# A change to a kernel

A Trainium2 kernel in raw Bass. Each change is traced through the code before it is run; then its result is given, and at the end why.

## The inputs

From the reference program:

~~~python
kernel_name = 'mk_adaln_attn_ffn_d2_seqx_r4_b45e8d'
~~~

The reference program's inputs, by name, type and shape:

~~~text
x: float32 [4, 512, 256]
cond_64: float32 [4, 64]
fside_16xSxS_0: float32 [16, 512, 512]
mask_BxS_bf1: bool [4, 512]
mask_BxS_bk0: bool [4, 512]
L0_cond_g_norm: float32 [256]
L0_cond_Wq: float32 [256, 1024]
L0_cond_Wkv: float32 [256, 128]
L0_cond_q_scale: float32 [64]
L0_cond_k_scale: float32 [64]
L0_cond_null_attn_bias: float32 [16]
L0_cond_w0: float32 [1, 256]
L0_cond_b0: float32 [256]
L0_cond_g0: float32 [256]
L0_cond_w1: float32 [256, 256]
L0_cond_b1: float32 [256]
L0_cond_g1: float32 [256]
L0_cond_w2: float32 [256, 16]
L0_cond_b2: float32 [16]
L0_cond_Wout: float32 [1024, 256]
L0_cond_g_out: float32 [256]
L0_attn_wq: float32 [256, 256]
L0_attn_wk: float32 [256, 256]
L0_attn_wv: float32 [256, 256]
L0_attn_wo: float32 [256, 256]
L0_cond2_wt: float32 [8, 256]
L0_cond2_wg: float32 [8, 64]
L0_cond2_w_gate: float32 [8, 256, 128]
L0_cond2_w_up: float32 [8, 256, 128]
L0_cond2_w_down: float32 [8, 128, 256]
L0_cond2_sw_gate: float32 [256, 256]
L0_cond2_sw_up: float32 [256, 256]
L0_cond2_sw_down: float32 [256, 256]
L0_ffn_w1_w: float32 [1024, 256]
L0_ffn_w1_s: float32 [1024]
L0_ffn_w2_w: float32 [1024, 256]
L0_ffn_w2_s: float32 [1024]
L0_ffn_h1_w: float32 [1024, 1024]
L0_ffn_h1_s: float32 [1024]
L0_ffn_h2_w: float32 [1024, 1024]
L0_ffn_h2_s: float32 [1024]
L0_ffn_w3_w: float32 [256, 1024]
L0_ffn_w3_s: float32 [256]
L1_cond_g_in: float32 [256]
L1_cond_null_attn_bias: float32 [16]
L1_cond_Wq: float32 [256, 1024]
L1_cond_Wkv: float32 [256, 128]
L1_cond_Wo: float32 [1024, 256]
L1_cond_g_out: float32 [256]
L1_attn_wq: float32 [256, 256]
L1_attn_bq: float32 [256]
L1_attn_wk: float32 [256, 256]
L1_attn_bk: float32 [256]
L1_attn_wv: float32 [256, 256]
L1_attn_bv: float32 [256]
L1_attn_wo: float32 [256, 256]
L1_attn_bo: float32 [256]
L1_cond2_wt: float32 [8, 256]
L1_cond2_wg: float32 [8, 64]
L1_cond2_w_gate: float32 [8, 256, 128]
L1_cond2_w_up: float32 [8, 256, 128]
L1_cond2_w_down: float32 [8, 128, 256]
L1_cond2_sw_gate: float32 [256, 256]
L1_cond2_sw_up: float32 [256, 256]
L1_cond2_sw_down: float32 [256, 256]
L1_ffn_attention_mask: float32 [4, 1, 1024, 1024]
L1_ffn_position_ids: int32 [4, 1024]
L1_ffn_router_w: float32 [256, 1]
L1_ffn_router_b: float32 [1]
L1_ffn_wq: float32 [256, 256]
L1_ffn_wk: float32 [256, 256]
L1_ffn_wv: float32 [256, 256]
L1_ffn_wo: float32 [256, 256]
L1_ffn_w1: float32 [256, 1024]
L1_ffn_w2: float32 [1024, 256]
L1_ffn_ln1: float32 [256]
L1_ffn_ln2: float32 [256]
~~~

## The kernel

This version passes the check below. Parts that the changes do not touch are left out, as marked.

~~~python
from contextlib import ExitStack
import numpy as np
import concourse.bass as bass
from concourse import mybir
ALU = mybir.AluOpType
ACT = mybir.ActivationFunctionType
AX = mybir.AxisListType
F32 = mybir.dt.float32
BF16 = mybir.dt.bfloat16
U8 = mybir.dt.uint8
F32R = mybir.dt.float32r
I32 = mybir.dt.int32
P = 128
B = 4
S = 512
NT = S // P
D = 256
# ... lines 18 to 43 left out
        self.banks, self.at = banks, {}
# ... lines 45 to 48 left out
        self.at[item] = (k, turn)
# ... lines 50 to 56 left out
    def emptied(self, item):
        return self.free[self.at[item][0]]
# ... lines 59 to 65 left out
    def wait_emptied(self, engine, item):
        k, turn = self.at[item]
        engine.wait_ge(self.free[k], turn + 1)
def ln_rows(dve, link, src, st, mv, ve, var_ready, std_ready, n_std, rstd, tiles):
    for t in range(tiles):
        ins = dve.bn_stats(st[:, t, :], src(t))
    link(ins)
    for t in range(tiles):
        ins = dve.bn_aggr(mv[:, t, :], st[:, t, :])
# ... lines 75 to 82 left out
def cond_tiles(nc, ctx, layer):
# ... lines 84 to 86 left out
    else:
        room = {"gate": sb("gate", [P, DC, NX, EW]), "up": sb("up", [P, DC, NX, EW]), "down": sb("down", [P, NX, D])}
        flat = {n: room[n][:, :, :, :].rearrange("p c e m -> p (c e m)") for n in ("gate", "up")}
        down = room["down"][:, :, :].rearrange("p e d -> p (e d)")
# ... lines 91 to 98 left out
        "sc": sb("sc", [P, 4]), "qr": sb("qr", [P, 2, DH]),
# ... lines 100 to 107 left out
    for half in range(2):
# ... lines 109 to 131 left out
    for half in range(2):
# ... lines 133 to 142 left out
        ins = dve.tensor_reduce(w["wn"][:, c, :].rearrange("p (j c) -> p j c", j=4)[:, :, 2 * s:2 * s + 2],
                                prod[:, 512 * s:512 * s + 512].rearrange("p (j e d) -> p j e d", j=4, d=DH), AX.X, ALU.add)
# ... lines 145 to 156 left out
    r.update(w1=take(1, DC, D), w2=take(1, DC, H), tab=take(1, NPOS)[0:H], b2=take(1, 1)[0:H])
    r.update(st=take(1, NP, 6), mv=take(1, NP, 2), ve=take(1, NP), rstd=take(1, NP))
    r.update(xst=take(1, B * NT, 6), xve=take(1, B * NT), square=take(1, DH))
    r.update(prod0=take(2, INNER), prod1=take(2, INNER), selectors=take(2, MC, P))
# ... lines 161 to 167 left out
def cond_attention(nc, env, w, layer, later=None, gated=None):
    L0 = layer == 0
    X, PS, ident, a, hTs = env["X"], env["PS"], env["ident"], env["dram"], env["hTs"]
    U = MC * NT
    N = B * U
    with ExitStack() as ctx:
        sb = lambda n, s, d=F32: ctx.enter_context(nc.sbuf_tensor(f"cb{layer}_" + n, s, d))
        sm = Sems(ctx, nc, COND_SEMS + (TABLE_SEMS if L0 else ""))
# ... lines 176 to 190 left out
        if L0:
            sc = sb("sc", [P, 3, 2, S])
# ... lines 193 to 207 left out
        def at(v):
            b, u = divmod(v, U)
            return b, u, u // NT, u % NT
# ... lines 211 to 213 left out
        def tensor_program(pe):
# ... lines 215 to 264 left out
            def turn_rows(item, count):
                bank = ring.put(pe, item)
                pe.wait_ge(sm["ca_rd"], count)
# ... lines 268 to 471 left out
        def vector_program(dve):
# ... lines 473 to 482 left out
            def keys_values(b):
# ... lines 484 to 488 left out
                if L0:
                    link(dve.tensor_tensor(k2[:, :, :], k, k, ALU.mult))
                    dve.tensor_reduce(ks[:, :], k2[:, :, :], AX.X, ALU.add).then_inc(sm["ca_ks"], 1)
# ... lines 492 to 539 left out
            def turn_rows(item, count):
                bank = ring.take(dve, item)
                dve.tensor_copy(rh[:, :], PS[:, bank, :]).then_inc(sm["ca_rh"], 1)
                dve.wait_ge(sm["ca_rh"], count)
# ... lines 544 to 651 left out
            def null_key_square():
# ... lines 653 to 656 left out
                dve.tensor_reduce(w["sc"][:, 1:2], r["square"], AX.X, ALU.add).then_inc(sm["cw_sum"], 1)
            def null_key():
                dve.wait_ge(sm["cw_root"], 1)
                link(dve.tensor_scalar(w["sc"][:, 2:3], w["sc"][:, 2:3], 1e-12, None, ALU.max))
# ... lines 661 to 851 left out
        def scalar_program(act):
# ... lines 853 to 917 left out
            if L0:
# ... lines 919 to 924 left out
                act.activation(w["sc"][:, 2:3], w["sc"][:, 1:2], ACT.Sqrt).then_inc(sm["cw_root"], 1)
# ... lines 926 to 1089 left out
def gated_attention(nc, env, w):
    X, PS, ident, hTs = env["X"], env["PS"], env["ident"], env["hTs"]
    UNITS = 2 * NT
    LAST = UNITS * GROUPS
    with ExitStack() as ctx:
        sb = lambda n, s, d=F32: ctx.enter_context(nc.sbuf_tensor("gb_" + n, s, d))
        sm = Sems(ctx, nc, GATED_SEMS)
# ... lines 1097 to 1320 left out
        def vector_program(dve):
# ... lines 1322 to 1339 left out
            def gates(b):
# ... lines 1341 to 1348 left out
                dve.tensor_reduce(gdiag[:, :], gd[:, :, :], AX.X, ALU.add).then_inc(sm["gt_gd"], 1)
# ... lines 1350 to 1369 left out
            def maxima(n):
# ... lines 1371 to 1375 left out
                dve.tensor_reduce(negated, bmax[:, n % 2], AX.X, ALU.max, negate=True).then_inc(sm["gt_nm"], 1)
# ... lines 1377 to 1623 left out
NE = 8
# ... lines 1625 to 1630 left out
def expert_tiles(nc, ctx, layer, room):
    sb = lambda n, s, d=F32: ctx.enter_context(nc.sbuf_tensor(f"ex{layer}_" + n, s, d))
    if room is None:
        room = {"gate": sb("gate", [P, DC, NX, EW]), "up": sb("up", [P, DC, NX, EW]), "down": sb("down", [P, NX, D])}
    return {**room, "wt": sb("wt", [P, DC, NE]), "wg": sb("wg", [G, NE]), "cond": sb("cond", [G, B]),
            "first": sb("first", [P, NE]), "rows": sb("rows", [P, NE, P]), "row_of": sb("row_of", [CR, NE, P], F32R)}
def load_experts(sp, a, w, sm, layer):
# ... lines 1638 to 1648 left out
    sp.dma_start(w["down"][:, 0:NE, :], a[pre + "w_down"].rearrange("e m h -> m e h")).then_inc(sm["ex_wd"], 16)
# ... lines 1650 to 1653 left out
    sp.dma_start(w["down"][:, NE:NX, :], a[pre + "sw_down"].rearrange("(e m) h -> m e h", m=EW)).then_inc(sm["ex_shared"], 16)
# ... lines 1655 to 1669 left out
               "m_full0 m_free0 y_full0 y_free0 z_full0 z_free0 ")
FFN_SEMS = "ff_in ff_h1in ff_h2in ff_w3in ff_x cw_in cw_chain cw_vnb cw_done st_D st_H st_S st_S3 st_T1 st_T2 st_T3 st_T4 "
HS = S // 2
KH = FC // 2
CHOICE_SEMS = ("rc_mask rc_pos rc_rep rc_S rc_chain m_full1 m_free1 l_full0 l_full1 l_full2 l_full3 l_free0 l_free1 l_free2 "
               "l_free3 rb_ang rb_sin rb_zero rb_chain rb_ss rb_std rb_hn rb_rope rb_sub rb_exp rb_proc rb_sum rb_row rb_store ")
KSEL = S // 8
R = KSEL - 1
HD = AD // 2
AV = AD + 1
YW = D + 1 + 2 * HD
LM = 1024
def expert_layer(nc, env, layer, wr, sel, later=None, out=None):
    L0 = layer == 0
    X, PS, ident, a = env["X"], env["PS"], env["ident"], env["dram"]
    with ExitStack() as ctx:
        sb = lambda n, s, d=F32: ctx.enter_context(nc.sbuf_tensor(f"eb{layer}_" + n, s, d))
        sm = Sems(ctx, nc, EXPERT_SEMS + (FFN_SEMS if L0 else CHOICE_SEMS))
# ... lines 1688 to 1690 left out
        lg, sc, pri, s1, s2, sc2 = (sb(n, [P, NT, NE]) for n in ("lg", "sc", "pri", "s1", "s2", "sc2"))
# ... lines 1692 to 1706 left out
        else:
# ... lines 1708 to 1713 left out
            xs, ms, ST, Y, rest = sel["xs"], sel["ms"], sel["ST"], sel["Y"], sel["rest"]
# ... lines 1715 to 1722 left out
            g, x2, pc = sb("g", [P, FC * R]), sb("x2", [R, D]), sb("pc", [R, D])
        gates, ups, spreads = Ring(sm, "g", (2, 3) if L0 else (2,)), Ring(sm, "u", (4, 5)), Ring(sm, "s", (6,))
# ... lines 1725 to 1730 stand in the diff
                def turn_x(b, c):
                    bank = mixed.put(pe, ("x", b, c))
                    for t in range(NT):
                        ins = pe.transpose(PS[:, bank, t * P:t * P + P], X[:, b * NT + t, c * P:c * P + P], ident)
# ... lines 1735 to 1756 left out
                def into(b, e):
                    if b == 0 and e in (0, 2, NE):
                        name, count = {0: ("ex_first", 4), 2: ("ex_more", 4), NE: ("ex_shared", 5)}[e]
                        pe.wait_ge(sm[name], 16 * count)
# ... lines 1761 to 1777 left out
                def down(b, e):
                    if e == 0:
                        ya.put(pe, ("down", b))
                        yb.put(pe, ("down", b))
# ... lines 1782 to 1787 left out
                    for c, ring in enumerate((ya, yb)):
                        ins = pe.matmul(PS[:, c, :], w["down"][:, e, c * P:c * P + P], hx[:, e % 2, :], start=(e == 0),
                                        stop=(e == NX - 1))
                        if e == NX - 1:
                            ins.then_inc(ring.filled(("down", b)), 1)
                    if e < NX - 1:
                        ins.then_inc(sm["ex_down"], 1)
                def feed_forward(b):
                    ya.wait_emptied(pe, ("down", b))
                    yb.wait_emptied(pe, ("down", b))
# ... lines 1798 to 1824 left out
                    ins.then_inc(yb.filled(("out", b)), 1)
# ... lines 1826 to 1833 left out
                    ins.then_inc(ya.filled(("out", b)), 1)
# ... lines 1835 to 1891 left out
                def null_values():
# ... lines 1893 to 1895 left out
                        ins = pe.matmul(PS[0:H, bank, 0:D], later["vnb"][:, m * H:m * H + H], later["wo"][:, m, :],
                                        start=(m == 0), stop=(m == MC - 1))
                    ins.then_inc(mixed.filled("vw"), 1)
                def rows(b, half):
                    bank = mixed.put(pe, ("rows", b, half))
                    for e in range(2):
                        t = 2 * half + e
                        for c in range(DC):
                            ins = pe.transpose(PS[:, bank, e * D + c * P:e * D + c * P + P], yT[:, c, t * P:t * P + P], ident)
                    ins.then_inc(mixed.filled(("rows", b, half)), 1)
                def token_weights(b):
                    bank = mixed.put(pe, ("wb", b))
                    ya.wait_emptied(pe, ("down", b))
                    yb.wait_emptied(pe, ("down", b))
                    if b == 0:
                        pe.wait_ge(sm["rc_rep"], 1)
                    for c in range(DC):
                        ins = pe.matmul(PS[:, bank, :], rrep[:, c, :], yT[:, c, :], start=(c == 0), stop=(c == DC - 1))
                    ins.then_inc(mixed.filled(("wb", b)), 1)
                def chosen_rows(b):
                    bank = mixed.put(pe, ("xs", b))
                    pe.wait_ge(sm["rc_S"], b + 1)
                    if b == 0:
                        pe.wait_ge(sm["rb_sin"], 1)
                    mixed.wait_emptied(pe, ("rows", b, 0))
                    mixed.wait_emptied(pe, ("rows", b, 1))
                    for t in range(NT):
                        ins = pe.matmul(PS[0:KSEL, bank, 0:YW], hot[:, t, :], Y[:, b * NT + t, :], start=(t == 0),
                                        stop=(t == NT - 1))
                    ins.then_inc(mixed.filled(("xs", b)), 1)
                def mask_columns(b):
                    bank = mixed.put(pe, ("A", b))
                    pe.wait_ge(sm["rc_mask"], 16 * (b + 1))
                    for kt in range(NT):
                        for t in range(NT):
                            ins = pe.matmul(PS[:, bank, kt * R:kt * R + R], M[:, t, kt * P:kt * P + P], hot[:, t, 0:R],
                                            start=(t == 0), stop=(t == NT - 1))
                    ins.then_inc(mixed.filled(("A", b)), 1)
                def turn_choice(b):
                    bank = mixed.put(pe, ("ST", b))
                    for t in range(NT):
                        ins = pe.transpose(PS[0:R, bank, t * P:t * P + P], hot[:, t, 0:R], ident)
                    ins.then_inc(mixed.filled(("ST", b)), 1)
                def chosen_mask(b):
                    bank = mixed.put(pe, ("ms", b))
                    mixed.wait_emptied(pe, ("A", b))
                    for kt in range(NT):
                        ins = pe.matmul(PS[0:R, bank, 0:R], A[:, kt, :], hot[:, kt, 0:R], start=(kt == 0), stop=(kt == NT - 1))
# ... lines 1944 to 1950 stand in the diff
                        if q == 0:
# ... lines 1952 to 1955 left out
                def queries_keys(ring, q):
                    bank = ring.put(pe, ("qk", q))
                    at(("T", q, 0)).wait_emptied(pe, ("T", q, 0))
                    for k, name in enumerate(("wq", "wk")):
                        for c in range(DC):
                            ins = pe.matmul(PS[0:R, bank, k * D:k * D + D], hnT[:, 0, c * R:c * R + R], wr[name][:, c, :],
                                            start=(c == 0), stop=(c == DC - 1))
                    ins.then_inc(ring.filled(("qk", q)), 1)
                def token_values(ring, q):
                    bank = ring.put(pe, ("v", q))
                    for c in range(DC):
                        ins = pe.matmul(PS[0:R, bank, 0:D], hnT[:, 0, c * R:c * R + R], wr["wv"][:, c, :], start=(c == 0),
                                        stop=(c == DC - 1))
                    ins.then_inc(ring.filled(("v", q)), 1)
                def turn_queries(ring, q):
                    bank = ring.put(pe, ("qkT", q))
                    pe.wait_ge(sm["rb_rope"], q + 1)
                    for i in range(2 * HC):
                        ins = pe.transpose(PS[:, bank, i * R:i * R + R],
                                           qp[:, HC * i:HC * i + HC, :].rearrange("p h d -> p (h d)"), ident[0:R, 0:R])
                    ins.then_inc(ring.filled(("qkT", q)), 1)
                def token_scores(ring, q, pair):
# ... lines 1978 to 1988 left out
                def turn_probabilities(ring, q):
                    for half in range(2):
                        bank = ring.put(pe, ("pT", q, half))
                        if half == 0:
                            pe.wait_ge(sm["rb_exp"], q + 1)
                        for i in range(8):
                            ins = pe.transpose(PS[0:R, bank, i * R:i * R + R], sT[:, 8 * half + i, :], ident[0:R, 0:R])
                        ins.then_inc(ring.filled(("pT", q, half)), 1)
                def mix_values(ring, q):
                    bank = ring.put(pe, ("av", q))
                    at(("v", q)).wait_emptied(pe, ("v", q))
                    if q == 0:
                        pe.wait_ge(sm["rb_zero"], 1)
# ... lines 2002 to 2007 left out
                def turn_mixed(ring, q):
                    bank = ring.put(pe, ("oT", q))
                    at(("av", q)).wait_emptied(pe, ("av", q))
                    for c in range(DC):
                        ins = pe.transpose(PS[:, bank, c * R:c * R + R], o[:, c * P:c * P + P], ident[0:R, 0:R])
                    ins.then_inc(ring.filled(("oT", q)), 1)
                def token_out(ring, q):
                    bank = ring.put(pe, ("wo", q))
                    at(("oT", q)).wait_emptied(pe, ("oT", q))
                    for c in range(DC):
                        ins = pe.matmul(PS[0:R, bank, 0:D], oT[:, c * R:c * R + R], wr["wo"][:, c, :], start=(c == 0),
                                        stop=(c == DC - 1))
                    ins.then_inc(ring.filled(("wo", q)), 1)
                def hidden(ring, q):
                    bank = ring.put(pe, ("h1", q))
                    at(("T", q, 1)).wait_emptied(pe, ("T", q, 1))
                    for m in range(FC):
                        for c in range(DC):
                            ins = pe.matmul(PS[:, bank, m * R:m * R + R], wr["w1"][:, c, m * P:m * P + P],
                                            hnT[:, 1, c * R:c * R + R], start=(c == 0), stop=(c == DC - 1))
                    ins.then_inc(ring.filled(("h1", q)), 1)
                def processed(ring, q):
                    bank = ring.put(pe, ("h2", q))
                    at(("h1", q)).wait_emptied(pe, ("h1", q))
                    for m in range(FC):
                        ins = pe.matmul(PS[0:R, bank, 0:D], g[:, m * R:m * R + R], wr["w2"][:, m, :], start=(m == 0),
                                        stop=(m == FC - 1))
                    ins.then_inc(ring.filled(("h2", q)), 1)
                def back_to_rows(ring, q):
                    for half in range(2):
                        bank = ring.put(pe, ("sc", q, half))
                        if half == 0:
                            pe.wait_ge(sm["rb_proc"], q + 1)
# ... lines 2041 to 2045 left out
                        ins.then_inc(ring.filled(("sc", q, half)), 1)
# ... lines 2047 to 2051 left out
                for b in range(B if L0 else 0):
                    for e in range(NX + 2):
# ... lines 2054 to 2059 left out
                        if e >= 2:
                            down(b, e - 2)
# ... lines 2062 to 2068 left out
                for b in range(0 if L0 else B):
                    more, q = b + 1 < B, b - 2
                    for e in range(NX):
                        into(b, e)
                        if e == 0 and b:
                            down(b - 1, NX - 2)
                            if b > 1:
                                chosen_mask(b - 2)
# ... lines 2077 to 2080 left out
                        if e == 1 and b:
                            down(b - 1, NX - 1)
                        if b > 1:
                            if e == 0:
                                turn_normed(mixed, q, 0)
                            elif e == 1:
                                queries_keys(mixed, q)
                                token_values(mixed, q)
                            elif e == 3:
                                token_scores(mixed, q, 0)
                            elif e == 5:
                                turn_probabilities(mixed, q)
                            elif e == 6:
                                mix_values(mixed, q)
                            elif e == 7:
                                turn_mixed(mixed, q)
                        if b and e == 2:
                            token_weights(b - 1)
# ... lines 2099 to 2101 left out
                        elif b and e == 8:
                            chosen_rows(b - 1)
                        elif b and e == 9:
                            mask_columns(b - 1)
                            turn_choice(b - 1)
                        if e >= 2:
                            down(b, e - 2)
# ... lines 2109 to 2112 left out
                        if b > 1:
                            if e == 2:
                                turn_queries(mixed, q)
                            elif e == 3:
# ... lines 2117 to 2123 stand in the diff
                                hidden(mixed, q - 1)
                            elif e == 5:
                                processed(mixed, q - 1)
                            elif e == 7:
# ... lines 2128 to 2169 stand in the diff
                    back_to_rows(late, 3)
            def vector_program(dve):
                link = Chain(dve, sm["ex_chain"])
                choose = None if L0 else Chain(dve, sm["rc_chain"])
                tok = None if L0 else Chain(dve, sm["rb_chain"])
# ... lines 2175 to 2183 left out
                def route_start(b):
# ... lines 2185 to 2189 left out
                    link(dve.tensor_reduce(mx[:, :], lg[:, :, :], AX.X, ALU.max))
                    dve.tensor_tensor(lg[:, :, :], lg[:, :, :], wide(mx), ALU.subtract).then_inc(sm["ex_ready"], 1)
                def pick(scores, top, chosen):
                    link(dve.tensor_reduce(top[:, :], scores[:, :, :], AX.X, ALU.max))
                    link(dve.tensor_tensor(pri[:, :, :], scores[:, :, :], wide(top), ALU.is_equal))
                    link(dve.tensor_tensor(pri[:, :, :], pri[:, :, :], first, ALU.mult))
                    link(dve.tensor_reduce(pm[:, :], pri[:, :, :], AX.X, ALU.max))
                    link(dve.tensor_tensor(chosen[:, :, :], pri[:, :, :], wide(pm), ALU.is_equal))
                def route_first(b):
                    dve.wait_ge(sm["ex_exp"], b + 1)
                    link(dve.tensor_reduce(su[:, :], lg[:, :, :], AX.X, ALU.add))
                    link(dve.reciprocal(su[:, :], su[:, :]))
                    link(dve.tensor_tensor(sc[:, :, :], lg[:, :, :], wide(su), ALU.mult))
                    pick(sc, m1, s1)
                def route_second(b):
                    link(dve.tensor_scalar(sc2[:, :, :], s1[:, :, :], -1.0, 1.0, ALU.mult, ALU.add))
                    link(dve.tensor_tensor(sc2[:, :, :], sc2[:, :, :], sc[:, :, :], ALU.mult))
                    link(dve.tensor_tensor(sc2[:, :, :], sc2[:, :, :], s1[:, :, :], ALU.subtract))
                    pick(sc2, m2, s2)
                def route_end(b):
# ... lines 2210 to 2213 left out
                    link(dve.tensor_tensor(s1[:, :, :], s1[:, :, :], sc[:, :, :], ALU.mult))
# ... lines 2215 to 2238 left out
                def copy_y(b):
                    bank = ya.take(dve, ("down", b))
                    dve.tensor_copy(yT[:, 0, :], PS[:, bank, :]).then_inc(ya.emptied(("down", b)), 1)
# ... lines 2242 to 2335 left out
                def add_out(b, i):
                    half, ring = ((1, yb), (0, ya))[i]
# ... lines 2338 to 2346 left out
                    xv = X[:, b * NT + 2 * half:b * NT + 2 * half + 2, :]
                    dve.tensor_tensor(xv, xv, ot[:, :, :], ALU.add).then_inc(sm["ff_x"], 1)
                def token_weights(b):
                    bank = mixed.take(dve, ("wb", b))
# ... lines 2351 to 2356 stand in the diff
                def count(b, t):
                    for n, (op, other, total) in enumerate(((ALU.is_gt, wr["ones"][:, :], gt),
                                                            (ALU.is_equal, wr["before"][:, t, :], eq))):
                        ins = dve.scalar_tensor_tensor(out=junk[:, n, :], in0=wb[:, :], scalar=wc[:, t:t + 1], in1=other,
                                                       op0=op, op1=ALU.mult, accum_out=total[:, t:t + 1])
                    choose(ins)
                def choice(b):
                    choose(dve.tensor_tensor(rank[:, :], gt[:, :], eq[:, :], ALU.add))
                    dve.tensor_copy(Y[:, b * NT:b * NT + NT, D], wc[:, :])
                    dve.tensor_tensor(hot[:, :, :], wr["ranks"][:, :].unsqueeze(1).to_broadcast([P, NT, KSEL]),
                                      rank[:, :].unsqueeze(2).to_broadcast([P, NT, KSEL]),
                                      ALU.is_equal).then_inc(sm["rc_S"], 1)
                def chosen_rows(b):
                    bank = mixed.take(dve, ("xs", b))
                    dve.tensor_copy(xs[:, b, :], PS[0:KSEL, bank, 0:YW]).then_inc(mixed.emptied(("xs", b)), 1)
                    mixed.wait_emptied(dve, ("xs", b))
                def angles():
# ... lines 2374 to 2376 left out
                    tok(dve.tensor_copy(posf[:, :], pi[:, :, :].rearrange("p b t -> p (b t)")))
                    tok(dve.tensor_tensor(f[:, :, :], posf[:, :].unsqueeze(2).to_broadcast([P, B * NT, HD]),
                                          wr["inv"][:, :].unsqueeze(1).to_broadcast([P, B * NT, HD]), ALU.mult))
                    tok(dve.tensor_scalar(n[:, :, :], f[:, :, :], 1 / TWO_PI, MAGIC, ALU.mult, ALU.add))
                    tok(dve.tensor_scalar(n[:, :, :], n[:, :, :], MAGIC, None, ALU.subtract))
                    tok(dve.scalar_tensor_tensor(out=r[:, :, :], in0=n[:, :, :], scalar=-TP_HIGH, in1=f[:, :, :], op0=ALU.mult,
                                                 op1=ALU.add))
                    tok(dve.scalar_tensor_tensor(out=r[:, :, :], in0=n[:, :, :], scalar=-TP_LOW, in1=r[:, :, :], op0=ALU.mult,
                                                 op1=ALU.add))
                    tok(dve.tensor_scalar(rc[:, :, :], r[:, :, :], float(np.pi / 2), None, ALU.add))
                    tok(dve.tensor_scalar(n[:, :, :], rc[:, :, :], PI_F, -TWO_PI, ALU.is_gt, ALU.mult))
                    tok(dve.tensor_tensor(rc[:, :, :], rc[:, :, :], n[:, :, :], ALU.add))
                    dve.tensor_scalar(r[:, :, :], r[:, :, :], PI_F, -PI_F, ALU.min, ALU.max)
                    dve.tensor_scalar(rc[:, :, :], rc[:, :, :], PI_F, -PI_F, ALU.min, ALU.max).then_inc(sm["rb_ang"], 1)
                    dve.memset(V[:, :, AD], 1.0)
# ... lines 2392 to 2404 stand in the diff
                def turn_normed(q, k):
                    item = ("T", q, k)
                    bank = at(item).take(dve, item)
                    if k == 0:
                        dve.tensor_tensor(rest[:, q * NT:q * NT + NT], Y[:, q * NT:q * NT + NT, D],
                                          PS[:, bank, DC * R:DC * R + 1].to_broadcast([P, NT]), ALU.is_le)
                    for c in range(DC):
                        ins = dve.tensor_scalar(hnT[:, k, c * R:c * R + R], PS[:, bank, c * R:c * R + R],
                                                wr["ln2" if k else "ln1"][:, c:c + 1], None, ALU.mult)
                    ins.then_inc(at(item).emptied(item), 1)
                def rope(q):
# ... lines 2416 to 2426 left out
                    if q == 0:
                        dve.wait_ge(sm["rb_zero"], 1)
                    dve.tensor_tensor(qp[:, :, 0:HD], ta[:, 0], tb[:, 0], ALU.subtract)
                    dve.tensor_tensor(qp[:, :, HD:AD], ta[:, 1], tb[:, 1], ALU.add).then_inc(sm["rb_rope"], 1)
                def token_scores(q):
# ... lines 2432 to 2441 left out
                    tok(dve.tensor_reduce(mxs[:, :], sT[:, :, :], AX.X, ALU.max))
                    dve.tensor_tensor(sT[:, :, :], sT[:, :, :], mxs[:, :].unsqueeze(2).to_broadcast([R, H, R]),
                                      ALU.subtract).then_inc(sm["rb_sub"], 1)
                def mix_values(q):
# ... lines 2446 to 2448 left out
                    tok(dve.reciprocal(rden[:, :], inside[:, :, AD]))
# ... lines 2450 to 2452 left out
                def token_out(q):
                    item = ("wo", q)
                    bank = at(item).take(dve, item)
                    dve.tensor_tensor(x1[:, q % 2, :], PS[0:R, bank, 0:D], xs[0:R, q, 0:D],
                                      ALU.add).then_inc(at(item).emptied(item), 1)
                    at(item).wait_emptied(dve, item)
                def processed(q):
                    item = ("h2", q)
                    bank = at(item).take(dve, item)
# ... lines 2462 to 2483 stand in the diff
                dve.tensor_copy(w["row_of"][:, :, :], w["rows"][0:CR, :, :]).then_inc(sm["ex_rowof"], 1)
# ... lines 2485 to 2527 left out
                for b in range(0 if L0 else B):
                    more, q = b + 1 < B, b - 2
                    for e in range(NX):
# ... lines 2531 to 2537 left out
                        if b > 1 and e == 0:
                            turn_normed(q, 0)
                        if b and e == 1:
# ... lines 2541 to 2546 stand in the diff
                            token_scores(q)
                        elif b > 1 and e == 6:
                            mix_values(q)
# ... lines 2550 to 2555 stand in the diff
                        if b and e == 7:
                            choice(b - 1)
                        elif b and e == 8:
                            chosen_rows(b - 1)
# ... lines 2560 to 2566 left out
                        if b > 1 and e == 8:
                            token_out(q)
                            rms(q, 1)
                        if b and e == 9:
                            rms(b - 1, 0)
                        if b > 1 and e == 9:
# ... lines 2573 to 2613 stand in the diff
                def copy_x(b):
                    bank = mixed.take(act, ("x", b, 0))
# ... lines 2616 to 2624 left out
                def copy_y(b):
                    bank = yb.take(act, ("down", b))
                    act.activation(yT[:, 1, :], PS[:, bank, :], ACT.Copy).then_inc(yb.emptied(("down", b)), 1)
# ... lines 2628 to 2657 left out
                def copy_rows(b, half):
                    bank = mixed.take(act, ("rows", b, half))
                    act.activation(Y[:, b * NT + 2 * half:b * NT + 2 * half + 2, 0:D],
                                   PS[:, bank, :].rearrange("p (t d) -> p t d", d=D),
                                   ACT.Copy).then_inc(mixed.emptied(("rows", b, half)), 1)
                def mask_columns(b):
                    bank = mixed.take(act, ("A", b))
                    act.activation(A[:, :, :], PS[:, bank, 0:NT * R].rearrange("p (t r) -> p t r", t=NT),
                                   ACT.Copy).then_inc(mixed.emptied(("A", b)), 1)
                def turn_choice(b):
                    bank = mixed.take(act, ("ST", b))
                    act.activation(ST[:, b, :], PS[0:R, bank, :], ACT.Copy).then_inc(mixed.emptied(("ST", b)), 1)
                def chosen_mask(b):
                    bank = mixed.take(act, ("ms", b))
                    act.activation(ms[:, b, :], PS[0:R, bank, 0:R], ACT.Copy).then_inc(mixed.emptied(("ms", b)), 1)
                def angles():
                    act.wait_ge(sm["rb_ang"], 1)
# ... lines 2675 to 2681 stand in the diff
                    item = ("v", q)
                    bank = at(item).take(act, item)
                    act.activation(V[:, :, 0:AD], PS[0:R, bank, 0:D].rearrange("p (h d) -> p h d", d=AD),
                                   ACT.Copy).then_inc(at(item).emptied(item), 1)
                def turn_queries(q):
                    item = ("qkT", q)
                    bank = at(item).take(act, item)
                    act.activation(qkT[:, :, :, :].rearrange("p k c r -> p (k c r)"), PS[:, bank, 0:2 * HC * R],
                                   ACT.Copy).then_inc(at(item).emptied(item), 1)
                def token_exponential(q):
                    act.wait_ge(sm["rb_sub"], q + 1)
                    act.activation(sT[:, :, :], sT[:, :, :], ACT.Exp).then_inc(sm["rb_exp"], 1)
                def turn_probabilities(q):
                    for half in range(2):
                        item = ("pT", q, half)
                        bank = at(item).take(act, item)
                        act.activation(pT[:, 8 * half:8 * half + 8, :].rearrange("p h r -> p (h r)"), PS[0:R, bank, 0:8 * R],
                                       ACT.Copy).then_inc(at(item).emptied(item), 1)
                def turn_mixed(q):
                    item = ("oT", q)
                    bank = at(item).take(act, item)
                    act.activation(oT[:, :], PS[:, bank, 0:DC * R], ACT.Copy).then_inc(at(item).emptied(item), 1)
                def hidden(q):
                    item = ("h1", q)
                    bank = at(item).take(act, item)
                    act.activation(g[:, :], PS[:, bank, 0:FC * R], ACT.Gelu_apprx_tanh).then_inc(at(item).emptied(item), 1)
# ... lines 2708 to 2724 left out
                for b in range(0 if L0 else B):
                    more, q = b + 1 < B, b - 2
                    for e in range(NX):
                        gate_copy(b, e)
                        if b > 1 and e == 0:
                            chosen_mask(b - 2)
# ... lines 2731 to 2735 left out
                        if b > 1:
                            if e == 1:
                                token_values(q)
                            elif e == 2:
                                turn_queries(q)
                            elif e == 4:
                                token_exponential(q)
                            elif e == 5:
                                turn_probabilities(q)
                            elif e == 7:
                                turn_mixed(q)
                        if b > 2 and e == 4:
                            hidden(q - 1)
# ... lines 2749 to 2754 left out
                        if b > 1 and e == 9:
                            root(q, 1)
                        if b and e == 9:
                            mask_columns(b - 1)
                            turn_choice(b - 1)
                            root(b - 1, 0)
# ... lines 2761 to 2784 stand in the diff
            def pool_program(pool):
                for step in (1, 2):
# ... lines 2787 to 2805 left out
            def sync_program(sp):
                load_experts(sp, a, w, sm, layer)
                if L0:
                    load_ffn(sp, a, wf, sm)
                    ya.wait_filled(sp, ("down", B - 1))
                    yb.wait_filled(sp, ("down", B - 1))
                    load_cond(sp, a, later, tmp, sm)
                else:
# ... lines 2814 to 2819 left out
                        sp.dma_start(M[:, :, :], a["L1_ffn_attention_mask"][b * LM:b * LM + S, 0:S]
                                     .rearrange("(t p) k -> p t k", p=P)).then_inc(sm["rc_mask"], 16)
# ... lines 2822 to 2828 stand in the diff
                    sp.wait_ge(sm["rb_store"], 16 * 2 * B)
            block.tensor(tensor_program)
# ... lines 2831 to 2858 left out
def chunked_attention(nc, env, w):
    X, PS, ident, hTs = env["X"], env["PS"], env["ident"], env["hTs"]
    N = B * NT
    VW = 32
    with ExitStack() as ctx:
        sb = lambda n, s, d=F32: ctx.enter_context(nc.sbuf_tensor("cd_" + n, s, d))
        sm = Sems(ctx, nc, CHUNKED_SEMS)
# ... lines 2866 to 2873 left out
        sc, pr, pt = sb("sc", [P, 2, HC, 4 * P]), sb("pr", [P, 2, HC, 4 * P]), sb("pt", [P, 4, S])
# ... lines 2875 to 2877 left out
        mixed = Ring(sm, "cc_m", (6, 7))
        bt = lambda s: divmod(s, NT)
        with nc.Block() as block:
# ... lines 2881 to 3179 left out
            def _(act):
# ... lines 3181 to 3189 left out
                def exponential(s):
                    act.wait_ge(sm["cc_sub"], s + 1)
                    act.activation(pr[:, s % 2], sc[:, s % 2], ACT.Exp).then_inc(sm["cc_exp"], 1)
# ... lines 3193 to 3224 left out
    w.update(w1=sb("w1", [P, DC, DF]), w2=sb("w2", [P, FC, D]), ln1=sb("ln1", [P, DC]), ln2=sb("ln2", [P, DC]),
             router=sb("router", [P, DC]), router_b=sb("router_b", [P, 1]), ones=sb("ones", [P, S]),
             before=sb("before", [P, NT, S]), ranks=sb("ranks", [P, KSEL]), inv=sb("inv", [P, HD]),
             last=sb("last", [KSEL, P]))
# ... lines 3229 to 3231 left out
    sm = w["loaded"]
# ... lines 3233 to 3250 left out
def program(nc, a, out):
    with ExitStack() as ctx:
        sb = lambda n, s, d=F32: ctx.enter_context(nc.sbuf_tensor(n, s, d))
        env = {"dram": a, "loads": Sems(ctx, nc, "rw_in kw_in gw_in")}
        env["PS"] = ctx.enter_context(nc.psum_tensor("PS", [P, 8, 512], F32))
        env["X"] = sb("X", [P, B * NT, D])
        env["rel"] = nc.dram_tensor("rel_table", [H, NPOS], F32).ap()
        cI, cCm = sb("ident", [P, P]), sb("causal", [P, P])
        env.update(ident=cI[:, :], head_of=sb("head_of", [P, SETS, 32]), causal=cCm[:, :])
        with ExitStack() as hctx:
            env["hTs"] = hctx.enter_context(nc.sbuf_tensor("hTs", [P, B * DC, S], F32))
# ... lines 3262 to 3266 left out
        with ExitStack() as hctx:
            w = cond_tiles(nc, hctx, 1)
            expert_layer(nc, env, 0, None, None, w)
            env["hTs"] = hctx.enter_context(nc.sbuf_tensor("hTs1", [P, B * DC, S], F32))
# ... lines 3271 to 3276 left out
                   "Y": sb("sel_Y", [P, B * NT, YW]), "rest": sb("sel_rest", [P, B * NT])}
# ... lines 3278 to 3284 left out
    half, col, s, m = p // DH, np.arange(32), np.arange(SETS), np.arange(MC)
# ... lines 3286 to 3297 left out
    at, ag, an = p // 32, p // NB % HC, p % NB
# ... lines 3299 to 3359 left out
~~~

## The check

Each version is built for the chip and then run in the instruction-level simulator with its race detector on. The run must end, and the outputs must be finite and agree with the reference within bounds. A version can fail by a data race, a semaphore race, a deadlock, NaN or inf, wrong values, a read of memory that it has not written, or a refusal by the build. The simulator fills memory that was never written with NaN and refuses most reads of bytes that still belong to an earlier tile.

## Change 1, to the kernel above

~~~diff
--- before.py
+++ after.py
@@ -1725,6 +1725,7 @@
         mixed, ya, yb = Ring(sm, "m", (7,) if L0 else (7, 3)), Ring(sm, "y", (0,)), Ring(sm, "z", (1,))
         late = None if L0 else Ring(sm, "l", (2, 4, 5, 6))
         at = lambda item: late if item in late.at else mixed
+        norm_at = lambda q, k: {(3, 0): 5, (2, 1): 6}.get((q, k), 2 * q + k)
         wide = lambda v: v[:, :].unsqueeze(2).to_broadcast([P, NT, NE])
         with nc.Block() as block:
             def tensor_program(pe):
@@ -1944,7 +1945,7 @@
                     ins.then_inc(mixed.filled(("ms", b)), 1)
                 def turn_normed(ring, q, k):
                     bank = ring.put(pe, ("T", q, k))
-                    pe.wait_ge(sm["rb_hn"], 2 * q + k + 1)
+                    pe.wait_ge(sm["rb_hn"], norm_at(q, k) + 1)
                     for c in range(DC):
                         ins = pe.transpose(PS[:, bank, c * R:c * R + R], hn[:, k, c * P:c * P + P], ident[0:R, 0:R])
                     if k == 0:
@@ -2117,7 +2118,7 @@
                                 token_scores(mixed, q, 1)
                             elif e == 8:
                                 token_out(mixed, q)
-                            elif e == 9:
+                            elif e == 9 and more:
                                 turn_normed(mixed, q, 1)
                         if b > 2:
                             if e == 4:
@@ -2128,42 +2129,43 @@
                                 back_to_rows(mixed, q - 1)
                 if not L0:
                     down(B - 1, NX - 2)
-                    chosen_mask(B - 2)
                     down(B - 1, NX - 1)
                     turn_normed(late, 2, 0)
+                    chosen_mask(2)
                     queries_keys(late, 2)
-                    token_weights(3)
-                    token_values(late, 2)
-                    hidden(late, 1)
                     rows(3, 0)
                     rows(3, 1)
+                    token_weights(3)
                     turn_queries(late, 2)
-                    processed(late, 1)
+                    turn_normed(mixed, 1, 1)
                     token_scores(late, 2, 0)
                     token_scores(late, 2, 1)
+                    hidden(late, 1)
+                    token_values(late, 2)
                     turn_probabilities(late, 2)
+                    processed(late, 1)
                     mix_values(late, 2)
-                    turn_mixed(late, 2)
-                    token_out(late, 2)
-                    back_to_rows(late, 1)
                     chosen_rows(3)
                     mask_columns(3)
+                    turn_mixed(late, 2)
+                    turn_normed(late, 3, 0)
+                    token_out(late, 2)
+                    queries_keys(late, 3)
                     turn_normed(late, 2, 1)
-                    turn_choice(3)
+                    back_to_rows(late, 1)
                     hidden(late, 2)
-                    turn_normed(late, 3, 0)
-                    queries_keys(late, 3)
-                    token_values(late, 3)
+                    turn_queries(late, 3)
                     chosen_mask(3)
-                    processed(late, 2)
-                    turn_queries(late, 3)
                     token_scores(late, 3, 0)
                     token_scores(late, 3, 1)
-                    back_to_rows(late, 2)
+                    token_values(late, 3)
+                    processed(late, 2)
                     turn_probabilities(late, 3)
+                    turn_choice(3)
                     mix_values(late, 3)
                     turn_mixed(late, 3)
                     token_out(late, 3)
+                    back_to_rows(late, 2)
                     turn_normed(late, 3, 1)
                     hidden(late, 3)
                     processed(late, 3)
@@ -2351,6 +2353,7 @@
                     dve.tensor_scalar(wb[:, :], PS[:, bank, :], wr["router_b"][:, 0:1], None,
                                       ALU.add).then_inc(mixed.emptied(("wb", b)), 1)
                     mixed.wait_emptied(dve, ("wb", b))
+                def own_weights():
                     choose(dve.tensor_tensor(own[:, :, :], wb[:, :].rearrange("p (t k) -> p t k", k=P),
                                              ident.unsqueeze(1).to_broadcast([P, NT, P]), ALU.mult))
                     choose(dve.tensor_reduce(wc[:, :], own[:, :, :], AX.X, ALU.add))
@@ -2392,13 +2395,13 @@
                     dve.memset(qp[:, :, :], 0.0).then_inc(sm["rb_zero"], 1)
                 def rms(q, k):
                     rows_of = xs[0:R, q, 0:D] if k == 0 else x1[:, q % 2, :]
-                    i = 2 * q + k
+                    i = norm_at(q, k)
                     tok(dve.tensor_tensor_reduce(out=sq[:, :], in0=rows_of, in1=rows_of, scale=1.0, scalar=0.0,
                                                  op0=ALU.mult, op1=ALU.add, accum_out=ss[:, i:i + 1]))
                     dve.tensor_scalar(ss[:, i:i + 1], ss[:, i:i + 1], 1 / D, 1e-6, ALU.mult, ALU.add).then_inc(sm["rb_ss"], 1)
                 def normed(q, k):
                     rows_of = xs[0:R, q, 0:D] if k == 0 else x1[:, q % 2, :]
-                    i = 2 * q + k
+                    i = norm_at(q, k)
                     dve.wait_ge(sm["rb_std"], i + 1)
                     tok(dve.reciprocal(rr[:, i:i + 1], ss[:, i:i + 1]))
                     dve.tensor_scalar(hn[:, k, :], rows_of, rr[:, i:i + 1], None, ALU.mult).then_inc(sm["rb_hn"], 1)
@@ -2462,22 +2465,19 @@
                     dve.tensor_tensor(x2[:, :], PS[0:R, bank, 0:D], x1[:, q % 2, :], ALU.add).then_inc(at(item).emptied(item), 1)
                     at(item).wait_emptied(dve, item)
                     dve.tensor_scalar(pc[:, :], x2[:, :], xs[0:R, q, D:D + 1], None, ALU.mult).then_inc(sm["rb_proc"], 1)
+                def kept_rows(q):
+                    for t in range(q * NT, q * NT + NT):
+                        ins = dve.scalar_tensor_tensor(out=Y[:, t, 0:D], in0=Y[:, t, 0:D], scalar=rest[:, t:t + 1],
+                                                       in1=X[:, t, :], op0=ALU.mult, op1=ALU.add)
+                    tok(ins)
                 def back_to_rows(q):
                     for half in range(2):
                         item = ("sc", q, half)
                         bank = at(item).take(dve, item)
                         t0 = q * NT + 2 * half
-                        for e in range(2):
-                            ins = dve.scalar_tensor_tensor(out=Y[:, t0 + e, 0:D], in0=Y[:, t0 + e, 0:D],
-                                                           scalar=rest[:, t0 + e:t0 + e + 1], in1=PS[:, bank, e * D:e * D + D],
-                                                           op0=ALU.mult, op1=ALU.add)
-                        ins.then_inc(at(item).emptied(item), 1)
-                    for half in range(2):
-                        item = ("sc", q, half)
-                        t0 = q * NT + 2 * half
-                        at(item).wait_emptied(dve, item)
-                        dve.tensor_tensor(Y[:, t0:t0 + 2, 0:D], Y[:, t0:t0 + 2, 0:D], X[:, t0:t0 + 2, :],
-                                          ALU.add).then_inc(sm["rb_row"], 1)
+                        dve.tensor_tensor(Y[:, t0:t0 + 2, 0:D], Y[:, t0:t0 + 2, 0:D],
+                                          PS[:, bank, :].rearrange("p (t d) -> p t d", d=D),
+                                          ALU.add).then_inc(at(item).emptied(item), 1)
                 dve.memset(comb[:, :, :], 0.0).then_inc(sm["ex_zero"], 1)
                 dve.wait_ge(sm["ex_small"], 16 * 5)
                 dve.tensor_copy(cb[:, :, :], w["cond"][:, :].unsqueeze(2).to_broadcast([G, B, P])).then_inc(sm["ex_cond"], 1)
@@ -2541,6 +2541,7 @@
                             copy_y(b - 1)
                         elif b and e == 2:
                             token_weights(b - 1)
+                            own_weights()
                         if b > 1 and e == 1:
                             rope(q)
                         elif b > 1 and e == 3:
@@ -2550,6 +2551,7 @@
                         if b > 2 and e == 5:
                             processed(q - 1)
                         elif b > 2 and e == 7:
+                            kept_rows(q - 1)
                             back_to_rows(q - 1)
                         if b and 4 <= e <= 7:
                             count(b - 1, e - 4)
@@ -2573,41 +2575,44 @@
                             normed(q, 1)
                         if more and e == 9:
                             route_end(b + 1)
-                        if b > 1 and e == 9:
+                        if b > 1 and e == 9 and more:
                             turn_normed(q, 1)
                         if b and e == 9:
                             normed(b - 1, 0)
                 if not L0:
                     copy_y(3)
                     turn_normed(2, 0)
+                    rope(2)
                     token_weights(3)
-                    rope(2)
-                    count(3, 0)
-                    count(3, 1)
+                    turn_normed(1, 1)
+                    token_scores(2)
+                    own_weights()
+                    for t in range(NT):
+                        count(3, t)
+                    choice(3)
                     processed(1)
-                    token_scores(2)
-                    count(3, 2)
-                    count(3, 3)
-                    choice(3)
+                    chosen_rows(3)
+                    rms(3, 0)
+                    normed(3, 0)
                     mix_values(2)
+                    turn_normed(3, 0)
                     token_out(2)
                     rms(2, 1)
-                    chosen_rows(3)
-                    rms(3, 0)
                     normed(2, 1)
                     turn_normed(2, 1)
-                    normed(3, 0)
+                    rope(3)
+                    kept_rows(1)
                     back_to_rows(1)
-                    turn_normed(3, 0)
-                    rope(3)
+                    token_scores(3)
+                    kept_rows(2)
                     processed(2)
-                    token_scores(3)
-                    back_to_rows(2)
                     mix_values(3)
                     token_out(3)
                     rms(3, 1)
                     normed(3, 1)
                     turn_normed(3, 1)
+                    kept_rows(3)
+                    back_to_rows(2)
                     processed(3)
                     back_to_rows(3)
             def scalar_program(act):
@@ -2675,7 +2680,7 @@
                     act.activation(Y[:, :, D + 1:D + 1 + HD], r[:, :, :], ACT.Sin)
                     act.activation(Y[:, :, D + 1 + HD:YW], rc[:, :, :], ACT.Sin).then_inc(sm["rb_sin"], 1)
                 def root(q, k):
-                    i = 2 * q + k
+                    i = norm_at(q, k)
                     act.wait_ge(sm["rb_ss"], i + 1)
                     act.activation(ss[:, i:i + 1], ss[:, i:i + 1], ACT.Sqrt).then_inc(sm["rb_std"], 1)
                 def token_values(q):
@@ -2761,24 +2766,24 @@
                 if not L0:
                     chosen_mask(2)
                     copy_y(3)
-                    token_values(2)
-                    hidden(1)
                     copy_rows(3, 0)
                     copy_rows(3, 1)
                     turn_queries(2)
                     token_exponential(2)
+                    hidden(1)
+                    token_values(2)
                     turn_probabilities(2)
+                    root(3, 0)
+                    mask_columns(3)
                     turn_mixed(2)
                     root(2, 1)
-                    mask_columns(3)
-                    root(3, 0)
+                    hidden(2)
+                    turn_queries(3)
+                    chosen_mask(3)
+                    token_exponential(3)
+                    token_values(3)
+                    turn_probabilities(3)
                     turn_choice(3)
-                    hidden(2)
-                    token_values(3)
-                    chosen_mask(3)
-                    turn_queries(3)
-                    token_exponential(3)
-                    turn_probabilities(3)
                     turn_mixed(3)
                     root(3, 1)
                     hidden(3)
@@ -2822,7 +2827,7 @@
                     o4 = out.rearrange("b (t p) d -> b p t d", p=P)
                     for b in range(B):
                         for half in range(2):
-                            sp.wait_ge(sm["rb_row"], 2 * b + half + 1)
+                            at(("sc", b, half)).wait_emptied(sp, ("sc", b, half))
                             t0 = 2 * half
                             sp.dma_start(o4[b][:, t0:t0 + 2, :], Y[:, b * NT + t0:b * NT + t0 + 2, 0:D])\
                               .then_inc(sm["rb_store"], 16)
~~~

### Trace

1. Hunks in order.
   - `norm_at` added: index 5 for (3,0) and 6 for (2,1), otherwise 2q+k.
   - PE `turn_normed` waits `rb_hn` by it.
   - PE loop: `turn_normed(mixed, q, 1)` only when `more`, so T(1,1) moves to the tail.
   - PE tail reordered: rings `late` (banks 2,4,5,6) and `mixed` (7,3). `rows(3, 0)` and `rows(3, 1)` now precede `token_weights(3)`.
   - DVE `token_weights` split, with `own_weights` as the second half.
   - `rms`, `normed`, `root` use `norm_at` (columns of `ss`, `rr`; `rb_ss`, `rb_std`, `rb_hn`).
   - `kept_rows` added (Y = Y*rest + X); `back_to_rows` becomes one add from PSUM; `rb_row` increments dropped.
   - DVE loop calls and DVE tail reordered.
   - ACT tail reordered.
   - SP waits on the `("sc", b, half)` emptied count instead of `rb_row`.

2. Norm counters. DVE order of `rms`: (0,0)=0; b=2: (0,1)=1, (1,0)=2; b=3: (1,1)=3, (2,0)=4; tail: (3,0)=5, (2,1)=6, (3,1)=7. The `normed` calls follow that same order, and the ACT tail has `root(3, 0)`, `root(2, 1)`, `root(3, 1)`. Every wait of i+1 therefore matches the i-th producer.

3. Does moving T(1,1) break `hn` or `hnT`? `normed(2, 1)` writes `hn[:, 1]` after DVE's tail `turn_normed(1, 1)`, whose `take` needs the PE transposes to be complete. `hnT[:, 1]` for (2,1) is written after taking T(2,1), which PE produces after `hidden(late, 1)`. For (3,1), T follows `hidden(late, 2)`. The Trainium skill says matmuls start and complete in program order, so those full counts cover the older reads.

4. `hnT[:, 0]`: `token_values(late, 2)` now runs later, but T(3,0) is put after `mix_values(late, 2)`, so DVE overwrites only after both readers of q=2. `g`, `pc`, `x1`: `processed(late, 1)` precedes `hidden(late, 2)`; `back_to_rows(late, 1)` precedes `processed(late, 2)`; DVE `processed(1)` precedes `token_out(3)` on `x1[:, 1]`. These reuses stay ordered.

5. `hot`: DVE `choice(3)` overwrites it, and the last old reader is PE `chosen_mask(2)`. DVE `token_scores(2)` comes before `choice(3)` and consumes PE scores issued after `chosen_mask(2)`. The inner lines of `token_scores` are left out, but its operand `sT` comes from that ring. No conflict appears there.

6. Mixed ring around the tail, two banks. Puts: A2 (slot a), ST2 (b), ms2 (a), rows30 (b), rows31 (a), wb3 (b), T11 (a), xs3 (b), A3 (a), ms3 (b), ST3 (a). The DVE order wb3, T11, xs3 and the ACT order ms2, rows30, rows31, A3, ms3, ST3 agree with it. No cycle shows: T(1,1) needs `rb_hn` at 4, reached in the b=3 trip, and T(3,0) needs 6, which DVE reaches before `mix_values(2)`.

7. The reordering also moved a wait. Who writes `yT` for b=3? DVE: `dve.tensor_copy(yT[:, 0, :], PS[:, bank, :]).then_inc(ya.emptied(("down", b)), 1)`. ACT: `act.activation(yT[:, 1, :], PS[:, bank, :], ACT.Copy).then_inc(yb.emptied(("down", b)), 1)`. The PE waits for these are inside `token_weights`: `ya.wait_emptied(pe, ("down", b))` and `yb.wait_emptied(pe, ("down", b))`. In the old tail `token_weights(3)` came before `rows(3, 0)`, so its waits covered the transposes too. `rows` itself is printed whole: a `mixed.put`, then `pe.transpose(..., yT[:, c, t * P:t * P + P], ident)` for c in 0 and 1, then the increment. It has no wait on `ya` or `yb`.

8. Does another PE wait, before `rows(3, 0)`, imply that ACT's `copy_y(3)` is done? PE tail in order:
   - `turn_normed(late, 2, 0)` waits `rb_hn` at 5, from DVE `normed(2, 0)` in the b=3 trip. That needed `root(2, 0)` on ACT, which precedes the ACT tail.
   - `chosen_mask(2)` waits A2 emptied, an ACT copy at b=3, e=9.
   - `queries_keys(late, 2)` waits T(2,0) emptied, by DVE after DVE's `copy_y(3)`. This covers half c=0 through DVE's queue, not half c=1.
   - `mixed.put` for rows30 reuses the slot of ST2, emptied by ACT `turn_choice(2)` in the loop. Even rows31 reuses the slot of ms2, and ACT's tail runs `chosen_mask(2)` first and `copy_y(3)` second.

   None of these increments follows ACT's write of `yT[:, 1, :]`.

9. Could DVE carry the order instead? DVE `turn_normed(2, 0)` waits only on T(2,0) full, and its operands are PSUM, Y and weights; nothing there comes from ACT's `copy_y(3)`. ACT also starts `copy_y(3)` only after copying ms2, which PE produces shortly before `queries_keys` and `rows`. So PE's c=1 transposes of `rows(3, 0)` and ACT's write of `yT[:, 1, :]` are unordered. Engines run in parallel and meet only through semaphores, as the Trainium skill's architecture page states. If the read wins, PE transposes batch 2's column half into batch 3's rows.

10. Remaining places. `kept_rows(q)` writes Y tiles 4q..4q+3 after DVE took xs(q), which PE made from all four tiles; `tok(ins)` orders it before the add. Its operands are SBUF tiles from partition 0, and the new add has one PSUM input, which is legal for VectorE. `rest` is set in `turn_normed(q, 0)` earlier. SP's new wait is on the increment attached to the final Y write of each half, so dropping `rb_row` loses nothing. `own_weights` follows `mixed.wait_emptied(dve, ("wb", b))`, so `wb` is ready.

11. Weighing: counters, ring order, buffer reuse and output stores hold on the printed lines. The one fault is `rows(3, 0)` hoisted above the two waits that protected `yT`. The ACT half has no replacing edge on any schedule, so the race detector is expected to report that SBUF read against ACT's write before any output comparison matters. Forecast: a data race on `yT`.

Verdict before the run: it fails with a data race (chance of passing: 7 in 100).

### Result

The version failed with a data race.

~~~text
RaceCondition: Single-core race (core 0)
READ(eb1_yT) without proper synchronization with prior op WRITE(eb1_yT) which is Activation instruction #1854, but this READ is only synchronized with Activation instructions through #1852.
Prior Instruction I-24471 : ACT Activation wait:S[z_full0]>=4 out=[dt.float32@eb1_yT_set+512:[[1024, 128], [1, 512]]] in=[dt.float32@PS_set+512:[[4096, 128], [1, 512]], 0, 1, 0] func=ActivationFunctionType.Copy  update:S[z_free0]++1
Current Instruction I-22997 :  PE Matmult out=[dt.float32@PS_set+1664:[[4096, 128], [1, 128]]] in=[dt.float32@ident_set:[[128, 128], [1, 128]], dt.float32@eb1_yT_set+512:[[1024, 128], [1, 128]]] start_tensor_calc=True stop_tensor_calc=True is_transpose=True tile_size=(128, 128) tile_position=(0, 0) 
~~~

## Trying a fix

Steps 7 to 9 found this. The WRITE is Activation #1854 of `copy_y(3)`, at `eb1_yT_set+512` with update `z_free0`; the PE transpose in `rows(3, 0)` is synchronized only through #1852. The tail needs both `("down", 3)` emptied waits ahead of `rows(3, 0)`.

~~~diff
--- before.py
+++ after.py
@@ -2134,4 +2134,6 @@
                     chosen_mask(2)
                     queries_keys(late, 2)
+                    ya.wait_emptied(pe, ("down", 3))
+                    yb.wait_emptied(pe, ("down", 3))
                     rows(3, 0)
                     rows(3, 1)
~~~

Both halves of `yT` are complete before any transpose of batch 3, and the put order that the change chose stays. No cycle arises: PE has already issued `down(B - 1, NX - 1)` and `chosen_mask(2)`, which are what the two copies need. The later waits in `token_weights(3)` become redundant. The remaining risk is a second fault in the reordered tail or in left-out lines, hidden by this early stop. Chance of passing: 85 in 100.

The patched version passed the check.

The run confirms that the two waits in the tail order the transposes after both copies and that no second fault shows in the check; the patched version was not run on a chip. That the tail needs both waits is too strong: by step 8 the wait in `queries_keys(late, 2)` already orders half c=0 through DVE's queue, and the message names the c=1 read although a c=0 transpose stands before it in `rows`. The wait on `yb` supplies the missing edge, and the wait on `ya` only states an order that holds already; a version with the `yb` wait alone was not run. The patch cures the fault and keeps `rows(3, 0)` ahead of `token_weights(3)`. The c=0 transposes now also wait for ACT's copy. `rows` itself still has no such wait, so another caller depends on an earlier one.

## Why change 1 failed

The deciding rule is that a read of what another engine writes needs a wait, direct or through a third engine, that reaches the writer of each part it reads. The message and the Trainium skill's architecture page bear it out: engines run in parallel and synchronize only through semaphores. Before the change, the two waits inside `token_weights(3)` stood ahead of the transposes on PE's queue and protected them.

A chip could be harmed too: PE could transpose batch 2's half (not run).

The trace in hindsight. The forecast was right. Steps 7 to 9 decided it, and the message confirms the half that step 8 named. Step 5 rested on the left-out inside of `token_scores`, and step 6 on left-out ring code and loop lines. The patched version keeps the renumbering by `norm_at`, the new tail orders, `kept_rows` and SP's wait without `rb_row`, and it passes; this settles those doubts for the simulator. The trace named no second fault.

To carry over. When calls on one engine are reordered, list the waits inside each call that moves later, and check that every access now ahead of it is still ordered, by a wait of its own or through another engine, after each conflicting access of another engine that it must follow, part by part of the buffer.
